# A change to a kernel

A Trainium2 kernel in raw Bass. Each change is traced through the code before it is run; then its result is given, and at the end why.

## The inputs

From the reference program:

~~~python
kernel_name = 'mk_decoder_postln_d2_seqx_r8_3a38f2'
~~~

The reference program's inputs, by name, type and shape:

~~~text
x: float32 [16, 64, 512]
ctx_4096: float32 [16, 64, 512]
mask_1x1xSxS2_ff0: float32 [1, 1, 64, 64]
L0_attn_wq: float32 [4096, 512]
L0_attn_wk: float32 [1024, 512]
L0_attn_wv: float32 [1024, 512]
L0_attn_wo: float32 [512, 4096]
L0_xattn_Wq: float32 [512, 64]
L0_xattn_Wkv: float32 [1024, 64]
L0_xattn_Wout: float32 [64, 512]
L0_xattn_b_out: float32 [64]
L0_xattn_g: float32 [1, 64, 1]
L0_ffn_gate_q: int32 [1792, 512]
L0_ffn_gate_s: float32 [1792, 4]
L0_ffn_up_q: int32 [1792, 512]
L0_ffn_up_s: float32 [1792, 4]
L0_ffn_down_q: int32 [512, 1792]
L0_ffn_down_s: float32 [512, 14]
L1_attn_w_qkv: float32 [512, 6144]
L1_attn_w_o: float32 [4096, 512]
L1_xattn_q_proj_w: float32 [4096, 512]
L1_xattn_k_proj_w: float32 [1024, 512]
L1_xattn_v_proj_w: float32 [1024, 512]
L1_xattn_o_proj_w: float32 [512, 4096]
L1_xattn_q_norm_w: float32 [128]
L1_xattn_k_norm_w: float32 [128]
L1_ffn_W_base: float32 [512, 512]
L1_ffn_b_base: float32 [512]
L1_ffn_W_gate: float32 [8, 512]
L1_ffn_W_thr: float32 [512]
L1_ffn_b_thr: float32 [1]
L1_ffn_A_w: float32 [8, 16, 512]
L1_ffn_B_w: float32 [8, 512, 16]
~~~

## The kernel

This version passes the check below. Parts that the changes do not touch are left out, as marked.

~~~python
from contextlib import ExitStack
import concourse.bass as bass
from concourse import mybir
F32 = mybir.dt.float32
F32R = mybir.dt.float32r
I32 = mybir.dt.int32
ALU = mybir.AluOpType
ACT = mybir.ActivationFunctionType
AX_X = mybir.AxisListType.X
P = 128
B, S, DM = 16, 64, 512
TOK = B * S
NT = TOK // P
KT = DM // P
NKV, G, HD = 8, 4, 128
HALF = TOK // 2
# ... lines 17 to 19 left out
FI = 1792
FSTEP = 256
NF = FI // FSTEP
E_, R_ = 8, 16
GC = E_ * R_ + E_ + 2
NEG = -1.0e30
def wait(eng, sem, n):
    if isinstance(n, int) and n <= 0:
        return
    eng.wait_ge(sem, n)
def carry_waits(eng, waits_passed):
    eng.sem_inc(waits_passed, 1)
def units(rms):
# ... lines 33 to 79 left out
def program(nc, a):
    with ExitStack() as ctx:
# ... lines 82 to 86 left out
        xTh = keep("xTh", [P, KT, TOK], F32R)
        xTl = keep("xTl", [P, KT, TOK], F32R)
        cTh = keep("cTh", [P, KT, TOK], F32R)
        cTl = keep("cTl", [P, KT, TOK], F32R)
        ident = keep("ident", [P, P])
# ... lines 92 to 97 left out
        banks = ctx.enter_context(nc.psum_tensor("banks", [P, 8 * 512], F32))
        pb = [banks[:, i * 512:(i + 1) * 512] for i in range(8)]
# ... lines 100 to 103 left out
            def sb(name, shape, dt=F32):
                return sa.enter_context(nc.sbuf_tensor(name, shape, dt))
# ... lines 106 to 143 left out
            def sb(name, shape, dt=F32):
                return sx.enter_context(nc.sbuf_tensor(name, shape, dt))
# ... lines 146 to 182 left out
        with ExitStack() as sf:
            def sb(name, shape, dt=F32):
                return sf.enter_context(nc.sbuf_tensor(name, shape, dt))
            f_q = sb("f_q", [P, 3, 1024], I32)
            f_s = sb("f_s", [P, 3, 1024])
            f_sg = sb("f_sg", [P, 2, HALF])
            f_w = sb("f_w", [P, 3, 1024])
            f_wh = sb("f_wh", [P, 3, 1024], F32R)
            f_wl = sb("f_wl", [P, 3, 1024], F32R)
            f_it = sb("f_it", [P, 2, HALF])
# ... lines 193 to 198 stand in the diff
            NGW = KT * DM + KT * GC + DM
            GW = (NGW + 127) // 128 * 128
            g_raw = sb("g_raw", [P, GW])
            g_h = sb("g_h", [P, GW], F32R)
            g_l = sb("g_l", [P, GW], F32R)
            g_bb = sb("g_bb", [P, DM])
            g_bt = sb("g_bt", [P, 1])
            g_hid = sb("g_hid", [P, NT, E_ * R_])
            g_lg = sb("g_lg", [P, NT, E_ + 2])
# ... lines 208 to 220 left out
        def f32(ap):
            return ap.bitcast(F32)
# ... lines 223 to 227 left out
        def xtile(t):
            return X[:, t * DM:(t + 1) * DM] if isinstance(t, int) else X[:, bass.ds(t * DM, DM)]
        const_in = sem("const_in")
        const_set = sem("const_set")
        pool_passed = sem("pool_passed")
# ... lines 233 to 261 left out
        ld_o = [sem(f"ld_o{c}") for c in range(4)]
        ld_b = sem("ld_b")
        pt_in = [sem(f"pt_in{n}") for n in range(2)]
        pq_out = sem("pq_out")
        turned = nc.dram_tensor("turned", (2, P, 512), F32, kind="Internal").ap()
        xs = {n: sem("x_" + n) for n in (
            "w0", "w1", "w2", "wneg", "wsp", "wos", "woc", "u", "u_out", "bm", "bc", "cin", "ctin0", "ctin1", "xhi", "xsp", "chi",
            "csp", "k", "kneg", "kexp", "kt", "ekt", "g", "gt", "m", "krz", "mr", "q", "qmax", "qsub", "qexp",
# ... lines 270 to 275 stand in the diff
        def stage_end(name):
            return {"attn0": (A["x_added"], 64), "xattn0": (xs["xcp"], 8), "ffn0": (fs["add"], NF * NT),
                    "attn1": (A["x_added"], 128), "xattn1": (A["x_added"], 192)}[name]
        def dve_norm_stats(dve, name, t, src):
            n = 8 * LN_NORMS[name]
            nc.vector.bn_stats(st6[:, t, :], src).then_inc(ln_bn, 1)
            dve.wait_ge(ln_bn, 2 * (n + t) + 1)
            nc.vector.bn_aggr(mv[:, t, :], st6[:, t, :]).then_inc(ln_bn, 1)
            dve.wait_ge(ln_bn, 2 * (n + t) + 2)
            nc.vector.tensor_scalar(var_eps[:, t:t + 1], mv[:, t, 1:2], EPS, None, ALU.add).then_inc(ln_stat, 1)
# ... lines 286 to 290 left out
        def dve_normalise(dve, name, t, src, dst):
            dve.wait_ge(ln_rstd, 8 * LN_NORMS[name] + t + 1)
            nc.vector.tensor_scalar(dst, src, mv[:, t, 0:1], rstd[:, t:t + 1],
                                    ALU.subtract, ALU.mult).then_inc(ln_done, 1)
        def pe_transpose_tile(pe, name, t, bank, free):
# ... lines 296 to 298 left out
            for k in range(KT):
                last = nc.tensor.transpose(bank[:, k * P:(k + 1) * P], X[:, t * DM + k * P:t * DM + (k + 1) * P],
                                           ident[:, :])
            last.then_inc(xt_done, 1)
        def act_transpose_tile(act, name, t, bank):
            n = 8 * XT_NORMS[name]
            act.wait_ge(xt_done, n + t + 1)
            nc.scalar.activation(xTh[:, :, t * P:(t + 1) * P], bank[:, :].rearrange("p (k n) -> p k n", k=KT),
                                 ACT.Copy).then_inc(xt_hi, 1)
        def dve_transpose_tile(dve, name, t, bank):
            n = 8 * XT_NORMS[name]
            dve.wait_ge(xt_hi, n + t + 1)
            nc.vector.tensor_tensor(xTl[:, :, t * P:(t + 1) * P], bank[:, :].rearrange("p (k n) -> p k n", k=KT),
                                    f32(xTh[:, :, t * P:(t + 1) * P]), ALU.subtract).then_inc(xt_ready, 1)
        class Stage:
            def __init__(self, name, index, rms, before, w_in, w_out, bias_in, per_head_bias, scale):
                self.name, self.index, self.rms, self.before = name, index, rms, before
                self.w_in, self.w_out, self.bias_in = w_in, w_out, bias_in
                self.per_head_bias, self.scale = per_head_bias, scale
                self.units = units(rms)
# ... lines 319 to 325 left out
            def chunk_of(self, u):
                kind, g, _ = self.units[u]
# ... lines 328 to 334 left out
            def need(self, eng, name, n):
                if isinstance(n, int) and n <= 0:
# ... lines 337 to 347 left out
        def pt_wait(eng, st, i, pair, more):
            wait(eng, pt_in[pair % 2], 16 * (16 * st.index + 2 * i + pair // 2 + more))
        def late_bank(st, t):
            return pb[2 * (t % 2) + 2] if st.name == "attn1" else pb[t % 2]
        def input_quarter(n):
            half, k = n // 2, 2 * (n % 2)
            cols = slice(half * HALF, (half + 1) * HALF)
# ... lines 355 to 360 left out
        def sp_attention(sp, st):
# ... lines 362 to 390 left out
            elif st.before:
                sp.wait_ge(*stage_end(st.before))
            if st.name == "attn0":
                load_w(0, 0, 0)
                for n in range(4):
                    dst, src = input_quarter(n)
                    sp.dma_start(dst, src).then_inc(xr_in[n], 16)
                    if n == 1:
                        load_w(0, 1, 1)
                sp.dma_start(ident[:, :], a["ident"]).then_inc(const_in, 16)
# ... lines 401 to 412 left out
            def step(i, before, more):
                first, second = (1, 2) if st.rms else (0, 1)
                for c in range(5):
                    if more:
                        if c < 4:
                            st.need(sp, "wo_ready", 4 * (i - 1) + c + 1)
                        else:
                            st.need(sp, "w_ready", 6 * i + 6)
                        load_w(i + 1, c, c)
                    if before and c in (1, 3) and not st.rms:
                        move_out(i - 1, 2 + c // 2)
                    if before and c in (2, 4) and not st.rms:
                        move_in(i - 1, 1 + c // 2)
                if before and st.rms:
                    for pair in (2, 3):
                        move_out(i - 1, pair)
                        move_in(i - 1, pair)
                for c in range(4):
                    if more:
                        st.need(sp, "w_ready", 6 * (i + 1) + c + 1)
                    else:
                        st.need(sp, "wo_ready", 4 * (i - 1) + c + 1)
                    load_o(i, c, c)
                    if c in (second, second + 1):
                        move_in(i, c - second)
                    if c in (first, second):
                        move_out(i, c - first)
                if more:
                    load_bias(i + 1)
                    st.need(sp, "w_ready", 6 * (i + 1) + 5)
                    load_w(i + 1, 5, 4)
# ... lines 444 to 452 left out
        def pe_unit(pe, st, i, u):
# ... lines 454 to 463 left out
            if kind != "kv":
                cols = slice(n * HALF, (n + 1) * HALF)
# ... lines 466 to 477 left out
        def pe_attention(pe, st):
            def scores(i, pair):
# ... lines 480 to 483 left out
                for c in range(2):
                    for m in range(4):
                        col = pair * 2 * P + m * S
# ... lines 487 to 515 left out
            def probs_v(i, pair):
# ... lines 517 to 520 left out
                for t in range(2):
                    cols = slice(t * G * S, (t + 1) * G * S)
# ... lines 523 to 592 left out
        def act_attention(act, st):
            def unit(i, u):
# ... lines 595 to 611 left out
                if kind == "q":
                    nc.scalar.activation(q_sb[:, :, g * S:(g + 1) * S], bank[:, :].rearrange("p (c s) -> p c s", c=8),
                                         ACT.Copy).then_inc(A["q_free" if st.rms else "proj_free"], 1)
                else:
                    dst = k_sb[:, n * HALF:(n + 1) * HALF] if kind == "k" else \
                        vst[:, 4 * n:4 * n + 4, :].rearrange("p t d -> p (t d)")
                    nc.scalar.activation(dst, bank[:, :], ACT.Copy).then_inc(A["proj_free"], 1)
            def k_scale(i, n):
                st.need(act, "kt_done", 2 * i + n + 1)
                st.need(act, "kf_ready", 1)
                nc.scalar.activation(k_sb[:, n * HALF:(n + 1) * HALF], pb[3][:, :], ACT.Copy,
                                     scale=kfac[:, 0:1]).then_inc(A["kt_ready"], 1)
# ... lines 624 to 690 left out
        def dve_attention(dve, st):
# ... lines 692 to 803 left out
            def order(group):
                if st.rms:
                    return group
                both = []
# ... lines 808 to 875 left out
        def pool_attention(pool, st):
# ... lines 877 to 897 left out
            def step(i, before, more):
                if st.rms:
                    if before:
                        q_root(i - 1, 3)
                    for n in range(3):
                        k_root(i, n)
                    if before:
                        normalise(i - 1, 2)
                    if more:
                        pool_split_chunk(pool, st, i + 1, 0)
                        pool_split_chunk(pool, st, i + 1, 1)
                    split_v(i, 0)
                    k_root(i, 3)
                    if before:
                        normalise(i - 1, 3)
                    q_root(i, 0)
                    q_root(i, 1)
                    split_v(i, 1)
                    normalise(i, 0)
                    if more:
                        pool_split_chunk(pool, st, i + 1, 2)
                    normalise(i, 1)
                    if more:
                        pool_split_chunk(pool, st, i + 1, 3)
                    q_root(i, 2)
                    if more:
                        pool_split_chunk(pool, st, i + 1, 4)
                        pool_split_chunk(pool, st, i + 1, 5)
                else:
                    if before:
                        normalise(i - 1, 2)
                        normalise(i - 1, 3)
                    if more:
                        pool_split_chunk(pool, st, i + 1, 0)
                    normalise(i, 0)
                    if more:
                        pool_split_chunk(pool, st, i + 1, 1)
                    normalise(i, 1)
                    if more:
                        for c in range(2, 6):
                            pool_split_chunk(pool, st, i + 1, c)
# ... lines 939 to 1010 left out
        def x_run(eng, order, event, after=None):
# ... lines 1012 to 1027 left out
        def pe_xattn_setup(pe):
# ... lines 1029 to 1036 left out
            pe.wait_ge(xs["w2"], 32)
            pe.wait_ge(A["s_out"], 32)
            nc.tensor.matmul(pb[2][:, 0:1], x_blk[:, :], x_bg[:, 0:1], start=True, stop=True).then_inc(xs["bm"], 1)
        def pe_xattn(pe):
            pe.wait_ge(xs["wsp"], 1)
            pe.wait_ge(xs["u_out"], 1)
            def key_rows(s, q):
# ... lines 1044 to 1046 left out
                cols = slice(s * P, (s + 1) * P)
# ... lines 1048 to 1054 left out
            def query_rows(s, q):
# ... lines 1056 to 1061 left out
                cols = slice(s * P, (s + 1) * P)
# ... lines 1063 to 1069 left out
            def event(kind, u, q):
# ... lines 1071 to 1117 left out
                elif kind == "VAR":
                    wait(pe, xs["osq"], q + 1)
# ... lines 1120 to 1146 left out
        def act_xattn_setup(act, part):
            if part == 0:
                act.wait_ge(xs["w0"], 16)
                nc.scalar.activation(x_wraw[:, 1, :], x_wraw[:, 1, :], ACT.Copy, scale=-1.0).then_inc(xs["wneg"], 1)
                act.wait_ge(xs["wneg"], 1)
                nc.scalar.activation(x_wh[:, :, :], x_wraw[:, :, :], ACT.Copy).then_inc(xs["chi"], 1)
# ... lines 1153 to 1159 left out
            act.wait_ge(xs["cin"], 16)
            nc.scalar.activation(x_ch[:, :], x_craw[:, :], ACT.Copy).then_inc(xs["chi"], 1)
            act.wait_ge(ln_done, 1)
            nc.scalar.activation(x_xh[:, :], xtile(0), ACT.Copy).then_inc(xs["xhi"], 1)
        def act_xattn(act):
            act.wait_ge(xs["bc"], 1)
            def event(kind, u, q):
                b, s = u % 2, u // 2
                if kind == "xhi" and not (isinstance(q, int) and q == 0):
                    wait(act, xs["q"], 8 * q)
                    nc.scalar.activation(x_xh[:, :], xtile(q), ACT.Copy).then_inc(xs["xhi"], 1)
# ... lines 1171 to 1180 left out
                elif kind == "kc":
                    wait(act, xs["kt"], 8 * q + u + 1)
                    wait(act, xs["g"], q)
                    nc.scalar.activation(x_ekT[:, b, :, s * P:(s + 1) * P],
                                         XB["kt"][:, :].rearrange("p (n d) -> p n d", n=4), ACT.Copy).then_inc(xs["ekt"], 1)
                elif kind == "qc":
                    wait(act, xs["qt"], 8 * q + u + 1)
                    wait(act, xs["out"], q)
                    nc.scalar.activation(x_q[:, b, :, s * P:(s + 1) * P],
                                         XB["qt"][:, :].rearrange("p (h n) -> p h n", h=4), ACT.Copy).then_inc(xs["qcp"], 1)
                elif kind == "gt":
                    wait(act, xs["g"], q + 1)
                    wait(act, xs["m"], 2 * q)
                    nc.scalar.activation(x_gt[:, :], XB["gm"][:, :], ACT.Copy).then_inc(xs["gt"], 1)
# ... lines 1195 to 1198 left out
                elif kind == "sq":
                    wait(act, xs["out"], q + 1)
                    wait(act, xs["var"], q)
                    nc.scalar.activation(x_sq[:, :], XB["out"][:, :], ACT.Square, bias=x_bc[:, 0:1]).then_inc(xs["osq"], 1)
                elif kind == "xh":
                    wait(act, xt_done, q + 1)
                    cols = slice(q * P, q * P + P) if isinstance(q, int) else bass.ds(q * P, P)
                    nc.scalar.activation(xTh[:, :, cols], XB["gm"][:, :].rearrange("p (k n) -> p k n", k=KT),
                                         ACT.Copy).then_inc(xt_hi, 1)
# ... lines 1208 to 1214 left out
        def dve_xattn_setup(dve, part):
            if part == 0:
                dve.wait_ge(xs["w1"], 32)
                nc.vector.tensor_reduce(x_wos[:, :], x_wo[:, :, :], AX_X, ALU.add).then_inc(xs["wos"], 1)
                dve.wait_ge(xs["wos"], 1)
                nc.vector.scalar_tensor_tensor(
                    x_woc[:, :, :], x_wos[:, :].rearrange("p (k o) -> p k o", o=1).to_broadcast([P, 4, S]), -1.0 / S,
                    x_wo[:, :, :], ALU.mult, ALU.add).then_inc(xs["woc"], 1)
                return
            dve.wait_ge(xs["bm"], 1)
            nc.vector.tensor_tensor(x_bc[:, :], x_bg[:, 0:1], pb[2][:, 0:1], ALU.subtract).then_inc(xs["bc"], 1)
        def dve_xattn(dve):
            def event(kind, u, q):
# ... lines 1228 to 1236 left out
                elif kind == "qs":
                    wait(dve, xs["qmax"], 4 * q + u + 1)
                    wait(dve, xs["qn"], 8 * q + 2 * u - 2)
                    nc.vector.tensor_tensor(
                        heads, x_q2, x_qmx[:, u % 2, :].rearrange("p (h o) -> p h o", o=1).to_broadcast([P, 2 * XH, XD]),
                        ALU.subtract).then_inc(xs["qsub"], 1)
                elif kind == "sm":
                    wait(dve, xs["qexp"], 4 * q + u + 1)
                    nc.vector.tensor_reduce(x_qs[:, u % 2, :], heads, AX_X, ALU.add).then_inc(xs["qsum"], 1)
# ... lines 1246 to 1263 left out
                elif kind == "ve":
                    wait(dve, xs["var"], q + 1)
                    wait(dve, xs["pw"], q)
                    nc.vector.tensor_scalar(x_ve[:, :], XB["out"][:, 0:8], EPS, None, ALU.add).then_inc(xs["ve"], 1)
                elif kind == "y":
                    wait(dve, xs["br"], q + 1)
                    wait(dve, xs["r"], q)
                    nc.vector.scalar_tensor_tensor(x_y[:, :], x_oc[:, :], x_bg[:, 1:2], XB["out"][:, :], ALU.mult,
                                                   ALU.mult).then_inc(xs["y"], 1)
                elif kind == "bn":
# ... lines 1274 to 1276 left out
                    carry_waits(dve, dve_passed)
                    nc.vector.bn_aggr(mv[:, 0, :], st6[:, 0, :]).then_inc(ln_bn, 1)
                    dve.wait_ge(ln_bn, 2 * q + 18)
                    nc.vector.tensor_scalar(var_eps[:, 0:1], mv[:, 0, 1:2], EPS, None, ALU.add).then_inc(ln_stat, 1)
                elif kind == "xn":
# ... lines 1282 to 1284 left out
                    nc.vector.tensor_scalar(x_xn[:, :], x_r[:, :], mv[:, 0, 0:1], rstd[:, 0:1],
                                            ALU.subtract, ALU.mult).then_inc(ln_done, 1)
                elif kind == "xl":
                    dve.wait_ge(xt_hi, q + 1)
                    cols = slice(q * P, q * P + P) if isinstance(q, int) else bass.ds(q * P, P)
                    nc.vector.tensor_tensor(xTl[:, :, cols], XB["gm"][:, :].rearrange("p (k n) -> p k n", k=KT),
                                            f32(xTh[:, :, cols]), ALU.subtract).then_inc(xt_ready, 1)
            def after(kind, u, q):
                if kind == "m" and u == 1 and q == NT - 1:
                    dve.wait_ge(xs["kt"], 8 * NT)
                    dve.wait_ge(xs["qt"], 8 * NT)
                    for c in range(3):
                        dequantise(dve, 0, c)
            x_run(dve, X_DVE, event, after)
        def pool_xattn_setup(pool):
            pool.wait_ge(xs["chi"], 1)
            nc.gpsimd.tensor_tensor(x_wl[:, :, :], x_wraw[:, :, :], f32(x_wh[:, :, :]),
                                    ALU.subtract).then_inc(xs["wsp"], 1)
        def context_low(pool, q):
            wait(pool, xs["chi"], q + 2)
            nc.gpsimd.tensor_tensor(x_cl[:, :], x_craw[:, :], f32(x_ch[:, :]), ALU.subtract).then_inc(xs["csp"], 1)
        def input_low(pool, q):
            wait(pool, xs["xhi"], q + 1)
            nc.gpsimd.tensor_tensor(x_xl[:, :], xtile(q), f32(x_xh[:, :]), ALU.subtract).then_inc(xs["xsp"], 1)
        def pool_xattn(pool):
            pool.wait_ge(*stage_end("attn0"))
            def event(kind, u, q):
                b, s = u % 2, u // 2
                if kind == "chi" and not (isinstance(q, int) and q == 0):
                    wait(pool, xs["cin"], 16 * (q + 1))
                    wait(pool, xs["k"], 8 * q)
                    carry_waits(pool, pool_passed)
                    nc.gpsimd.tensor_scalar(x_ch[:, :], x_craw[:, :], 1.0, 0.0, ALU.mult, ALU.add).then_inc(xs["chi"], 1)
# ... lines 1318 to 1321 left out
                elif kind == "cl" and not (isinstance(q, int) and q == 0):
                    context_low(pool, q)
                elif kind == "xl" and not (isinstance(q, int) and q == 0):
                    input_low(pool, q)
                elif kind == "en":
                    wait(pool, xs["qrec"], 4 * q + s + 1)
                    wait(pool, xs["qt"], 8 * q + u - 3)
                    nc.gpsimd.tensor_tensor(
                        x_en[:, u % 4, :].rearrange("p (h d) -> p h d", h=XH),
                        x_e[:, u % 4, :].rearrange("p (h d) -> p h d", h=XH),
                        x_qr[:, s % 2, XH * b:XH * b + XH].rearrange("p (h o) -> p h o", o=1).to_broadcast([P, XH, XD]),
                        ALU.mult).then_inc(xs["qn"], 1)
                elif kind == "r":
                    wait(pool, xs["y"], q + 1)
                    wait(pool, ln_done, 8 + q)
                    nc.gpsimd.tensor_tensor(x_r[:, :], x_y[:, :], xtile(q), ALU.add).then_inc(xs["r"], 1)
# ... lines 1338 to 1340 left out
                elif kind == "cp":
                    wait(pool, ln_done, 8 + q + 1)
                    carry_waits(pool, pool_passed)
                    nc.gpsimd.tensor_copy(xtile(q), x_xn[:, :]).then_inc(xs["xcp"], 1)
            def after(kind, u, q):
                if kind == "cp" and q == NT - 2:
                    low_weight(pool, 0, 0)
                    low_weight(pool, 0, 1)
            x_run(pool, X_POOL, event, after)
# ... lines 1350 to 1382 stand in the diff
                            w = f_gate(m, which, k)
# ... lines 1384 to 1491 stand in the diff
                dve_norm_stats(dve, "ffn0", t, xtile(t))
                if t >= 1:
                    dve_normalise(dve, "ffn0", t - 1, xtile(t - 1), xtile(t - 1))
                if t >= 5:
                    dve_transpose_tile(dve, "ffn0", t - 5, pb[(t - 5) % 2])
            dve_normalise(dve, "ffn0", NT - 1, xtile(NT - 1), xtile(NT - 1))
# ... lines 1498 to 1506 stand in the diff
                cols = slice(n * HALF, (n + 1) * HALF)
# ... lines 1508 to 1542 stand in the diff
            [slice(k * DM, (k + 1) * DM) for k in range(KT)]
        def g_part(tile, k, what):
            if what == "base":
                return tile[:, k * DM:(k + 1) * DM]
            if what == "gate":
                return tile[:, KT * DM + k * GC:KT * DM + k * GC + 2 * P]
            return tile[:, KT * DM + KT * GC:NGW]
        def sp_ffn1(sp):
            sp.wait_ge(A["wo_ready"], 96)
            sp.dma_start(g_bb[:, :], a["g_bbase"].to_broadcast([P, DM])).then_inc(gs["in3"], 16)
            sp.dma_start(g_bt[:, :], a["g_bthr"].to_broadcast([P, 1])).then_inc(gs["in3"], 16)
# ... lines 1554 to 1563 left out
        def pool_split_ffn1(pool, n):
            cols = G_PARTS[n]
            pool.wait_ge(gs["in0"] if n == 0 else gs["in1"] if n == 1 else gs["in2"], 16)
            nc.gpsimd.tensor_scalar(g_h[:, cols], g_raw[:, cols], 1.0, 0.0, ALU.mult, ALU.add).then_inc(gs["hi"], 1)
            pool.wait_ge(gs["hi"], n + 1)
            nc.gpsimd.tensor_tensor(g_l[:, cols], g_raw[:, cols], f32(g_h[:, cols]),
                                    ALU.subtract).then_inc(gs["w"], 1)
        def pool_ffn1(pool):
            pool.wait_ge(gs["in3"], 32)
            for t in range(NT):
                pool.wait_ge(xt_done, 24 + t + 1)
                nc.gpsimd.tensor_tensor(xtile(t), xtile(t), g_bb[:, :], ALU.add).then_inc(gs["xb"], 1)
            for t in range(NT):
                pool_norm_root(pool, "ffn1", t)
        def dve_ffn1(dve):
# ... lines 1579 to 1583 left out
            def spread(per_tile, n):
                return per_tile.rearrange("p (t o) -> p t o", o=1).to_broadcast([P, NT, n])
            def route():
                link(nc.vector.tensor_reduce(g_mx[:, :], g_lg[:, :, 0:E_], AX_X, ALU.max))
                dve.wait_ge(gs["in3"], 32)
                nc.vector.tensor_scalar(g_e[:, :, E_:E_ + 2], g_lg[:, :, E_:E_ + 2], g_bt[:, 0:1], -1.0,
                                        ALU.add, ALU.mult)
                nc.vector.tensor_tensor(g_e[:, :, 0:E_], g_lg[:, :, 0:E_], spread(g_mx[:, :], E_),
                                        ALU.subtract).then_inc(gs["res"], 1)
                dve.wait_ge(gs["exp"], 1)
                nc.vector.tensor_scalar(g_sum[:, 1, :], g_e[:, :, E_], 1.0, None, ALU.add)
                link(nc.vector.tensor_reduce(g_sum[:, 0, :], g_e[:, :, 0:E_], AX_X, ALU.add))
                link(nc.vector.reciprocal(g_rec[:, :, :], g_sum[:, :, :]))
                link(nc.vector.tensor_tensor(g_ad[:, :, :], g_e[:, :, 0:E_], spread(g_rec[:, 0, :], E_), ALU.mult))
                link(nc.vector.scalar_tensor_tensor(g_w[:, :, :], spread(g_rec[:, 1, :], E_), -0.125,
                                                    g_ad[:, :, :], ALU.mult, ALU.add))
                link(nc.vector.tensor_scalar(g_w[:, :, :], g_w[:, :, :], 0.0, None, ALU.max))
                link(nc.vector.tensor_reduce(g_ws[:, 0, :], g_w[:, :, :], AX_X, ALU.add))
                link(nc.vector.tensor_scalar(g_ws[:, 1, :], g_ws[:, 0, :], 0.0, None, ALU.is_equal))
                link(nc.vector.tensor_tensor(g_ws[:, 0, :], g_ws[:, 0, :], g_ws[:, 1, :], ALU.add))
                link(nc.vector.reciprocal(g_wr[:, :], g_ws[:, 0, :]))
                link(nc.vector.tensor_tensor(g_wn[:, :, :], g_w[:, :, :], spread(g_wr[:, :], E_), ALU.mult))
            def weigh(n):
                rows = slice(4 * n, 4 * n + 4)
                dve.wait_ge(gs["hd"], 4 * n + 4)
                nc.vector.scalar_tensor_tensor(
# ... lines 1610 to 1612 left out
                    ALU.mult, ALU.mult).then_inc(gs["z"], 1)
            def low_z(n):
                dve.wait_ge(gs["zhi"], n + 1)
                nc.vector.tensor_tensor(g_zl[:, 4 * n:4 * n + 4, :], pb[6 + n][:, :].rearrange("p (t n) -> p t n", t=4),
                                        f32(g_zh[:, 4 * n:4 * n + 4, :]), ALU.subtract).then_inc(gs["zr"], 1)
# ... lines 1618 to 1642 left out
        def act_hidden(act, t):
            act.wait_ge(gs["ev"], t + 1)
            nc.scalar.activation(g_hid[:, t, :], GATE[t % 2][:, 0:E_ * R_], ACT.Copy).then_inc(gs["hd"], 1)
# ... lines 1646 to 1654 left out
        def pe_ffn1(pe):
# ... lines 1656 to 1666 left out
            def transpose(n):
                pe.wait_ge(gs["z"], n + 1)
                for m in range(4):
                    last = nc.tensor.transpose(pb[6 + n][:, m * P:(m + 1) * P], g_z[:, 4 * n + m, :], ident[:, :])
                last.then_inc(gs["zt"], 1)
            def experts(t):
                pe.wait_ge(gs["zr"], t // 4 + 1)
                mm3(pb[t][:, :], (g_zh[:, t, :], g_zl[:, t, :]),
                    (g_part(g_h, 0, "up"), g_part(g_l, 0, "up")), False, True).then_inc(gs["p2"], 1)
# ... lines 1676 to 1692 left out
        def act_ffn1(act):
# ... lines 1694 to 1697 left out
            for n in range(2):
                act.wait_ge(gs["zt"], n + 1)
                nc.scalar.activation(g_zh[:, 4 * n:4 * n + 4, :], pb[6 + n][:, :].rearrange("p (t n) -> p t n", t=4),
                                     ACT.Copy).then_inc(gs["zhi"], 1)
# ... lines 1702 to 1719 left out
        def _(act):
            for n in range(4):
                act.wait_ge(xr_in[n], 16)
                nc.scalar.activation(input_split(xTh, n), input_quarter(n)[0], ACT.Copy).then_inc(x0_hi, 1)
# ... lines 1724 to 1730 left out
        def _(dve):
            for n in range(4):
                dve.wait_ge(x0_hi, n + 1)
                nc.vector.tensor_tensor(input_split(xTl, n), input_quarter(n)[0], f32(input_split(xTh, n)),
                                        ALU.subtract).then_inc(x0_ready, 1)
# ... lines 1736 to 1752 left out
def kernel(**inputs):
# ... lines 1754 to 1757 left out
    def col(w):
        return w.T.reshape(-1, P, w.shape[0]).transpose(1, 0, 2)
    def chunks(wq, wk, wv, order):
# ... lines 1761 to 1763 left out
        parts = {"q": q, "k": k, "v": w}
# ... lines 1765 to 1777 left out
    gu = np.stack([gq, uq]).transpose(3, 4, 2, 0, 1, 5).reshape(NF, 2, P, 1024)
    dq = v["L0_ffn_down_q"].T.reshape(NF, 1, 2, P, DM).transpose(0, 1, 3, 2, 4).reshape(NF, 1, P, 1024)
    f_q = np.concatenate([gu, dq], axis=1)
    sc = lambda s: s.T.reshape(KT, NF, 2, P)
    gus = np.stack([sc(v["L0_ffn_gate_s"]), sc(v["L0_ffn_up_s"])]).transpose(2, 3, 0, 1, 4).reshape(NF, 2, 1024)
    ds = v["L0_ffn_down_s"].T.reshape(NF, 1, 1024)
    f_s = np.concatenate([gus, ds], axis=1)
# ... lines 1785 to 1792 left out
    gate = np.concatenate([v["L1_ffn_A_w"].reshape(E_ * R_, DM), v["L1_ffn_W_gate"], v["L1_ffn_W_thr"][None],
                           np.zeros((1, DM), np.float32)], axis=0)
    up = v["L1_ffn_B_w"].transpose(0, 2, 1).reshape(E_ * R_, DM)
# ... lines 1796 to 1834 left out
~~~

## The check

Each version is built for the chip and then run in the instruction-level simulator with its race detector on. The run must end, and the outputs must be finite and agree with the reference within bounds. A version can fail by a data race, a semaphore race, a deadlock, NaN or inf, wrong values, a read of memory that it has not written, or a refusal by the build. The simulator fills memory that was never written with NaN and refuses most reads of bytes that still belong to an earlier tile. The race detector takes semaphore waits and drains, with what follows from them, as order. Queue order serves between TensorE's matmuls and transposes, except in the row-tile case below; on another engine it does not order a compute instruction's write after an earlier compute instruction's read, whatever the distance. It also counts as data races, when nothing orders them, two engines on one PSUM bank and 32-partition quadrant, reads included; two matmuls from different row tiles of one tiling mode into one bank and quadrant; and two Pool instructions in which different Q7 cores both read or both write the same 16 partitions, the cores being counted from each operand's start partition. A wait on an engine's compute instruction covers its earlier compute instructions. Most reads of SBUF or PSUM bytes last written under another tensor's name are refused, padding included.

## Change 1, to the kernel above

~~~diff
--- before.py
+++ after.py
@@ -193,6 +193,9 @@
             f_ih = sb("f_ih", [P, 2, TOK], F32R)
             f_il = sb("f_il", [P, 2, TOK], F32R)
             f_c = sb("f_c", [P, 2, TOK])
+            f_t = sb("f_t", [P, 2, 4, HALF])
+            f_sr = sb("f_sr", [P, P])
+            f_sc = sb("f_sc", [P, NF * 16])
         with ExitStack() as sg:
             def sb(name, shape, dt=F32):
                 return sg.enter_context(nc.sbuf_tensor(name, shape, dt))
@@ -270,6 +273,8 @@
             "qsum", "qrec", "qn", "qt", "qcp", "out", "oc", "osq", "var", "ve", "pw", "br", "y", "r", "xcp")}
         fs = {n: sem("f_" + n) for n in (
             "in0", "in1", "in2", "dq", "whi", "w", "gu", "sg", "it", "ihi", "i", "dn", "add", "cin", "chi", "c")}
+        for n, earlier in (("part", "osq"), ("both", "y"), ("all", "r")):
+            fs[n] = xs[earlier]
         gs = {n: sem("g_" + n) for n in (
             "in0", "in1", "in2", "in3", "hi", "w", "p1", "ev", "hd", "ch", "exp", "z", "zt", "zhi", "zr", "p2", "res", "xb",
             "out")}
@@ -1350,33 +1355,48 @@
         def sp_ffn0(sp):
             def load(i):
                 for c in range(3):
-                    wait(sp, fs["dq"], 3 * (i - 1) + c + 1)
-                    q, s = a["f_q"], a["f_s"]
-                    if isinstance(i, int):
-                        q, s = q[i, c], s[i:i + 1, c].to_broadcast([P, 1024])
+                    if c == 2 or i < 2:
+                        wait(sp, fs["dq"], 3 * i + c - 2 if i < 2 else 4 + i - 1)
                     else:
-                        q = q[bass.ds(i, 1), c].rearrange("o p n -> p (o n)")
-                        s = s[bass.ds(i, 1), c].to_broadcast([P, 1024])
-                    sp.dma_start(f_q[:, c, :], q).then_inc(fs[f"in{c}"], 16)
-                    sp.dma_start(f_s[:, c, :], s).then_inc(fs[f"in{c}"], 16)
+                        wait(sp, fs["whi"], 3 * (i - 1) + c + 1)
+                    sp.dma_start(f_q[:, c, :], a["f_q"][i, c]).then_inc(fs[f"in{c}"], 16)
+                    if c == 2 or i == 0:
+                        sp.dma_start(f_s[:, c, :], a["f_s"][i:i + 1, c].to_broadcast([P, 1024])).then_inc(fs[f"in{c}"], 16)
             sp.wait_ge(xs["k"], 64)
             sp.wait_ge(xs["q"], 64)
             load(0)
             load(1)
             sp.wait_ge(*stage_end("xattn0"))
+            for i in range(NF):
+                sp.dma_start(f_sr[16 * i:16 * i + 16, :], a["f_s"][i, 0:2].rearrange("m (r o) -> (m r) o", r=8)
+                             ).then_inc(xs["w2"], 16)
             sp.dma_start(f_c[:, :, :], a["ctxT"][:, 0:2, :]).then_inc(fs["cin"], 16)
-            sp.wait_ge(fs["c"], 2)
-            sp.dma_start(f_c[:, :, :], a["ctxT"][:, 2:4, :]).then_inc(fs["cin"], 16)
-            with sp.Fori(2, NF) as i:
+            for i in range(2, NF):
                 load(i)
+                if i == 3:
+                    sp.wait_ge(fs["c"], 2)
+                    sp.dma_start(f_c[:, :, :], a["ctxT"][:, 2:4, :]).then_inc(fs["cin"], 16)
         def f_gate(m, which, k):
             return slice((which * KT + k) * P, (which * KT + k + 1) * P)
+        F_BANKS = (0, 1, 2, 3, 6, 7)
+        F_DOWN = ((f_wh[:, 2], f_wl[:, 2]), (f_wl[:, 0], f_wl[:, 1]))
+        def f_nth(i, u):
+            return 4 * (i - 1) + u
+        def f_bank(i, u, p):
+            return pb[F_BANKS[(8 * f_nth(i, u) + p) % 6]]
+        def f_product(i, u, p):
+            return 6 + 8 * f_nth(i, u) + p
+        def f_scale(i, u, which, k):
+            col = 16 * i + 8 * (u % 2) + 4 * which + k
+            return f_sc[:, col:col + 1]
+        def f_part(u, j):
+            return f_t[:, u % 2, j, :]
         def pe_ffn0(pe, first_half):
-            def step(i, units):
+            def first_step(units):
                 for u in units:
                     n, m = u // 2, u % 2
-                    wait(pe, fs["w"], 3 * i + m + 1)
-                    wait(pe, fs["it"], 4 * i + u - 1)
+                    wait(pe, fs["w"], m + 1)
+                    wait(pe, fs["it"], u - 1)
                     cols = slice(n * HALF, (n + 1) * HALF)
                     for which in range(2):
                         for k in range(KT):
@@ -1384,108 +1404,163 @@
                             last = mm3(pb[2 * which + u % 2][:, :], (f_wh[:, m, w], f_wl[:, m, w]),
                                        (xTh[:, k, cols], xTl[:, k, cols]), k == 0, k == KT - 1)
                     last.then_inc(fs["gu"], 1)
+            def groups(i, u):
+                n, m = u // 2, u % 2
+                cols = slice(n * HALF, (n + 1) * HALF)
+                pe.wait_ge(fs["whi"], 3 * i + m + 1)
+                for p in range(8):
+                    before = 8 * f_nth(i, u) + p - 6
+                    if before >= 0:
+                        pe.wait_ge(*((fs["both"], NT + before // 2 + 1) if p % 2 else (fs["part"], NT + before // 2 + 1)))
+                    elif p == 0:
+                        pe.wait_ge(fs["it"], 4)
+                        pe.wait_ge(fs["dq"], 4)
+                    w = f_gate(m, p // 4, p % 4)
+                    nc.tensor.matmul(f_bank(i, u, p)[:, :], f_wh[:, m, w], xTh[:, p % 4, cols], start=True, stop=False)
+                    nc.tensor.matmul(f_bank(i, u, p)[:, :], f_wh[:, m, w], xTl[:, p % 4, cols], start=False,
+                                     stop=True).then_inc(fs["gu"], 1)
             def down(i, tiles):
+                d_h, d_l = F_DOWN[i % 2]
                 for t in tiles:
-                    wait(pe, fs["w"], 3 * i + 3)
+                    wait(pe, fs["w"], 3 + i)
                     wait(pe, fs["i"], 4 * i + (2 if t < 4 else 4))
                     wait(pe, fs["add"], 8 * i + t - 1)
                     for m in range(2):
                         h = slice(t * P, (t + 1) * P)
                         w = slice(m * DM, (m + 1) * DM)
                         last = mm3(pb[4 + t % 2][:, :], (f_ih[:, m, h], f_il[:, m, h]),
-                                   (f_wh[:, 2, w], f_wl[:, 2, w]), m == 0, m == 1)
+                                   (d_h[:, w], d_l[:, w]), m == 0, m == 1)
                     last.then_inc(fs["dn"], 1)
             if first_half:
-                step(0, [0, 1])
+                first_step([0, 1])
                 return
             pe.wait_ge(xt_ready, 8)
-            step(0, [2, 3])
-            down(0, range(4))
-            with pe.Fori(1, NF) as i:
-                step(i, [0, 1])
-                down(i - 1, range(4, NT))
-                step(i, [2, 3])
-                down(i, range(4))
+            first_step([2, 3])
+            pe.wait_ge(xs["w2"], 32 + 16 * NF)
+            nc.tensor.transpose(pb[7][:, 0:NF * 16], f_sr[0:NF * 16, :], ident[0:NF * 16, 0:NF * 16]).then_inc(fs["gu"], 1)
+            down(0, (0, 1))
+            for i in range(1, NF):
+                groups(i, 0)
+                down(i - 1, (2, 3))
+                groups(i, 1)
+                down(i - 1, (4, 5))
+                groups(i, 2)
+                down(i - 1, (6, 7))
+                groups(i, 3)
+                down(i, (0, 1))
+            down(NF - 1, (2, 3))
             for t in range(4, NT):
                 down(NF - 1, [t])
                 pe_transpose_tile(pe, "ffn0", t - 4, pb[t % 2], (fs["it"], 4 * NF))
             for t in range(4, NT):
                 pe_transpose_tile(pe, "ffn0", t, pb[t % 2], (fs["it"], 4 * NF))
         def high_weight(act, i, c):
-            wait(act, fs["dq"], 3 * i + c + 1)
-            if c < 2:
-                wait(act, fs["gu"], 4 * (i - 1) + 3 + c)
-            else:
-                wait(act, fs["dn"], 8 * i)
-            nc.scalar.activation(f_wh[:, c, :], f_w[:, c, :], ACT.Copy).then_inc(fs["whi"], 1)
+            wait(act, fs["dq"], c + 1 if i == 0 else 4 + i)
+            if c == 2:
+                wait(act, fs["dn"], 8 * (i - 1))
+            dst = F_DOWN[i % 2][0] if c == 2 else f_wh[:, c, :]
+            nc.scalar.activation(dst, f_w[:, c, :], ACT.Copy).then_inc(fs["whi"], 1)
         def act_ffn0(act):
             def silu(i, u):
-                wait(act, fs["gu"], 4 * i + u + 1)
+                if i == 0:
+                    act.wait_ge(fs["gu"], u + 1)
+                    gate = pb[u % 2][:, :]
+                else:
+                    act.wait_ge(fs["all"], NT + 2 * f_nth(i, u) + 1)
+                    gate = f_part(u, 0)
                 wait(act, fs["it"], 4 * i + u - 1)
-                nc.scalar.activation(f_sg[:, u % 2, :], pb[u % 2][:, :], ACT.Silu).then_inc(fs["sg"], 1)
+                nc.scalar.activation(f_sg[:, u % 2, :], gate, ACT.Silu).then_inc(fs["sg"], 1)
             def high_hidden(i, u):
                 n, m = u // 2, u % 2
                 wait(act, fs["it"], 4 * i + u + 1)
                 wait(act, fs["dn"], 8 * (i - 1) + 4 * n + 4)
                 nc.scalar.activation(f_ih[:, m, n * HALF:(n + 1) * HALF], f_it[:, u % 2, :],
                                      ACT.Copy).then_inc(fs["ihi"], 1)
-            def step(i, before, more):
-                silu(i, 0)
-                silu(i, 1)
-                high_hidden(i, 0)
-                if before:
-                    high_weight(act, i, 2)
-                silu(i, 2)
-                high_hidden(i, 1)
-                if more:
-                    high_weight(act, i + 1, 0)
-                silu(i, 3)
-                high_hidden(i, 2)
-                high_hidden(i, 3)
-                if more:
-                    high_weight(act, i + 1, 1)
-            step(0, False, True)
-            with act.Fori(1, NF - 1) as i:
-                step(i, True, True)
-            step(NF - 1, True, False)
+            def integers(i, m):
+                act.wait_ge(fs[f"in{m}"], 32 + 16 * i)
+                act.wait_ge(fs["gu"], 3 + m if i == 1 else f_product(i - 1, 2 + m, 7))
+                nc.scalar.activation(f_wh[:, m, :], f_q[:, m, :], ACT.Copy).then_inc(fs["whi"], 1)
+            def parts(i, u, js):
+                for j in js:
+                    act.wait_ge(fs["gu"], f_product(i, u, 2 * j))
+                    if j == 0:
+                        act.wait_ge(fs["dq"], 4)
+                        act.wait_ge(fs["it"], 4 * i + u - 1)
+                    nc.scalar.activation(f_part(u, j), f_bank(i, u, 2 * j)[:, :], ACT.Copy,
+                                         scale=f_scale(i, u, j // 2, 2 * (j % 2))).then_inc(fs["part"], 1)
+            silu(0, 0)
+            silu(0, 1)
+            high_hidden(0, 0)
+            silu(0, 2)
+            high_hidden(0, 1)
+            integers(1, 0)
+            silu(0, 3)
+            high_hidden(0, 2)
+            high_hidden(0, 3)
+            integers(1, 1)
+            for i in range(1, NF):
+                for u in range(4):
+                    parts(i, u, (0, 1))
+                    if (i, u) != (1, 0):
+                        high_hidden(i - (u == 0), (u - 1) % 4)
+                    parts(i, u, (2, 3))
+                    silu(i, u)
+                    if u == 0 and i > 1:
+                        integers(i, 1)
+                    if u == 1:
+                        high_weight(act, i, 2)
+                    if u == 3 and i < NF - 1:
+                        integers(i + 1, 0)
+            high_hidden(NF - 1, 3)
             for t in range(NT):
                 act_transpose_tile(act, "ffn0", t, pb[t % 2])
         def dequantise(dve, i, c):
-            wait(dve, fs[f"in{c}"], 32 * (i + 1))
-            wait(dve, fs["w"], 3 * (i - 1) + c + 1)
+            dve.wait_ge(fs[f"in{c}"], 32 * (i + 1))
+            if i > 0:
+                dve.wait_ge(fs["w"], 2 + i)
             nc.vector.tensor_tensor(f_w[:, c, :], f_q[:, c, :], f_s[:, c, :], ALU.mult).then_inc(fs["dq"], 1)
         def dve_ffn0(dve):
             def hidden(i, u):
                 wait(dve, fs["sg"], 4 * i + u + 1)
                 wait(dve, fs["i"], 4 * i + u - 1)
-                nc.vector.tensor_tensor(f_it[:, u % 2, :], pb[2 + u % 2][:, :], f_sg[:, u % 2, :],
-                                        ALU.mult).then_inc(fs["it"], 1)
+                up = pb[2 + u % 2][:, :]
+                if i > 0:
+                    dve.wait_ge(fs["all"], NT + 2 * f_nth(i, u) + 2)
+                    up = f_part(u, 2)
+                nc.vector.tensor_tensor(f_it[:, u % 2, :], up, f_sg[:, u % 2, :], ALU.mult).then_inc(fs["it"], 1)
             def add(i, t):
                 wait(dve, fs["dn"], 8 * i + t + 1)
                 wait(dve, fs["add"], 8 * (i - 1) + t + 1 if t < 4 else 8 * i + 4)
                 nc.vector.tensor_tensor(xtile(t), pb[4 + t % 2][:, :], xtile(t), ALU.add).then_inc(fs["add"], 1)
-            def step(i, before, more):
-                hidden(i, 0)
-                hidden(i, 1)
-                if before:
-                    for t in range(4, NT):
-                        add(i - 1, t)
-                hidden(i, 2)
-                if more:
-                    dequantise(dve, i + 1, 0)
-                hidden(i, 3)
-                if not more:
-                    return
-                for t in range(4):
-                    add(i, t)
-                    if t == 1:
-                        dequantise(dve, i + 1, 1)
-                dequantise(dve, i + 1, 2)
+            def parts(i, u):
+                for j in range(4):
+                    dve.wait_ge(fs["gu"], f_product(i, u, 2 * j + 1))
+                    dve.wait_ge(fs["part"], NT + 4 * f_nth(i, u) + j + 1)
+                    nc.vector.scalar_tensor_tensor(f_part(u, j), f_bank(i, u, 2 * j + 1)[:, :],
+                                                   f_scale(i, u, j // 2, 2 * (j % 2) + 1), f_part(u, j), ALU.mult,
+                                                   ALU.add).then_inc(fs["both"], 1)
             dve.wait_ge(xs["xcp"], 8)
-            step(0, False, True)
-            with dve.Fori(1, NF - 1) as i:
-                step(i, True, True)
-            step(NF - 1, True, False)
+            for u in range(4):
+                hidden(0, u)
+            dve.wait_ge(fs["gu"], 5)
+            nc.vector.tensor_copy(f_sc[:, :], pb[7][:, 0:NF * 16]).then_inc(fs["dq"], 1)
+            dve.wait_ge(fs["dq"], 4)
+            add(0, 0)
+            add(0, 1)
+            for i in range(1, NF):
+                for u in range(4):
+                    parts(i, u)
+                    if u == 0:
+                        dequantise(dve, i, 2)
+                    if u < 3:
+                        add(i - 1, 2 * u + 2)
+                    elif i < NF - 1:
+                        add(i, 0)
+                    hidden(i, u)
+                    if u < 3:
+                        add(i - 1, 2 * u + 3)
+                    elif i < NF - 1:
+                        add(i, 1)
             for t in range(NT):
                 add(NF - 1, t)
                 wait(dve, fs["add"], 8 * (NF - 1) + t + 1)
@@ -1498,9 +1573,9 @@
             for t in range(3, NT):
                 dve_transpose_tile(dve, "ffn0", t, pb[t % 2])
         def low_weight(pool, i, c):
-            wait(pool, fs["whi"], 3 * i + c + 1)
-            nc.gpsimd.tensor_tensor(f_wl[:, c, :], f_w[:, c, :], f32(f_wh[:, c, :]),
-                                    ALU.subtract).then_inc(fs["w"], 1)
+            pool.wait_ge(fs["whi"], c + 1 if i == 0 else 3 * i + 3)
+            w_h, w_l = F_DOWN[i % 2] if c == 2 else (f_wh[:, c, :], f_wl[:, c, :])
+            nc.gpsimd.tensor_tensor(w_l, f_w[:, c, :], f32(w_h), ALU.subtract).then_inc(fs["w"], 1)
         def pool_ffn0(pool):
             def low_hidden(i, u):
                 n, m = u // 2, u % 2
@@ -1508,35 +1583,29 @@
                 wait(pool, fs["ihi"], 4 * i + u + 1)
                 nc.gpsimd.tensor_tensor(f_il[:, m, cols], f_it[:, u % 2, :], f32(f_ih[:, m, cols]),
                                         ALU.subtract).then_inc(fs["i"], 1)
-            def split_context(h):
-                pool.wait_ge(fs["cin"], 16 * (h + 1))
-                for m in range(2):
-                    k = 2 * h + m
-                    carry_waits(pool, pool_passed)
-                    nc.gpsimd.tensor_scalar(cTh[:, k, :], f_c[:, m, :], 1.0, 0.0, ALU.mult,
-                                            ALU.add).then_inc(fs["chi"], 1)
-                    pool.wait_ge(fs["chi"], k + 1)
-                    nc.gpsimd.tensor_tensor(cTl[:, k, :], f_c[:, m, :], f32(cTh[:, k, :]),
-                                            ALU.subtract).then_inc(fs["c"], 1)
-            def step(i, before, more):
-                low_hidden(i, 0)
-                low_hidden(i, 1)
-                if before:
-                    low_weight(pool, i, 2)
-                low_hidden(i, 2)
-                if more:
-                    low_weight(pool, i + 1, 0)
-                low_hidden(i, 3)
-                if more:
-                    low_weight(pool, i + 1, 1)
+            def split_context(k):
+                pool.wait_ge(fs["cin"], 16 * (k // 2 + 1))
+                carry_waits(pool, pool_passed)
+                nc.gpsimd.tensor_scalar(cTh[:, k, :], f_c[:, k % 2, :], 1.0, 0.0, ALU.mult, ALU.add).then_inc(fs["chi"], 1)
+                pool.wait_ge(fs["chi"], k + 1)
+                nc.gpsimd.tensor_tensor(cTl[:, k, :], f_c[:, k % 2, :], f32(cTh[:, k, :]), ALU.subtract).then_inc(fs["c"], 1)
+            def total(i, u, which):
+                pool.wait_ge(fs["both"], NT + 4 * f_nth(i, u) + 2 * which + 2)
+                nc.gpsimd.tensor_tensor(f_part(u, 2 * which), f_part(u, 2 * which), f_part(u, 2 * which + 1),
+                                        ALU.add).then_inc(fs["all"], 1)
             pool.wait_ge(xs["out"], NT)
             low_weight(pool, 0, 2)
-            step(0, False, True)
-            split_context(0)
-            split_context(1)
-            with pool.Fori(1, NF - 1) as i:
-                step(i, True, True)
-            step(NF - 1, True, False)
+            for u in range(4):
+                low_hidden(0, u)
+            for i in range(1, NF):
+                for u in range(4):
+                    total(i, u, 0)
+                    total(i, u, 1)
+                    low_hidden(i, u)
+                    if u == 1:
+                        low_weight(pool, i, 2)
+                    if u == 3 and 1 <= i <= KT:
+                        split_context(i - 1)
             for t in range(NT):
                 pool_norm_root(pool, "ffn0", t)
         G_PARTS = [slice(KT * DM, KT * DM + KT * GC), slice(KT * DM + KT * GC, NGW)] + \
~~~

### Trace

1. Hunks in order.
 - Allocation: `f_t` (16384 B per partition), `f_sr` (512 B), `f_sc` (448 B).
 - Semaphores: `part`/`both`/`all` alias `osq`/`y`/`r`.
 - `sp_ffn0`: gate/up scales load only for i=0. Seven `f_sr` DMAs are added on `w2`, the loop is unrolled, and the second `f_c` load moves to i=3.
 - PE: `first_step`, a scale transpose into `pb[7]`, `groups` over banks 0,1,2,3,6,7, and `down` reading `F_DOWN`.
 - ACT: `integers`, `parts`, new order. DVE: `parts`, the `f_sc` copy, new order. Pool: `total`, with `split_context` spread out.

2. Space. The printed sf buffers total 94208 B and become 111552 B. The four xT/cT tensors, X and ident add 82432 B, giving 193984 B. About 208 KiB (212992 B) is usable. Lines 92 to 97 are left out, so the full total and the overlay with the other scopes cannot be formed.

3. Do the alias bases hold? `osq`, `y` and `r` each rise once per q on ACT, DVE and Pool, so they end at NT=8. The new increments come from the same three engines, and the new waits use NT plus a count. `w2` stood at 32, and PE waits for 32+112=144. All seven DMAs are needed for that value, and SP issues them after `xcp` 8. The bases are consistent.

4. Scale path. `f_sr` rows 16i+8m+4which+k hold `f_s[i,m]` in 128-column rows, because the host layout is (NF, m, which, KT, P). Rows 0..111 are written and `f_sr[0:NF * 16, :]` reads exactly those. The transpose gives [128,112], and `f_sc` is filled over all 112 columns. `f_scale` uses col 16i+8(u%2)+4which+k, which is the same order. The scale belongs to the output feature, which is the product's PSUM partition. Product p=2j has which=j//2 and k=2(j%2); p=2j+1 has k one higher. The values match.

5. Is `pb[7]` or `pb[6]` still read by xattn? PE passes `xt_ready` 8 and `w2` 144 (hence `xcp` 8) before writing. The DVE copy waits `gu` 5: four units plus the transpose. `groups(1,0)` waits `it` 4 and `dq` 4, so banks 0..3 have been consumed and bank 7 copied.

6. Bank rotation. Product n reuses the bank of n-6. At (1,0), p=6 has before=0 and waits `part` 9, the first ACT read; p=7 has before=1 and waits `both` 9. At (1,1), p=0 is n=8, before=2, `part` 10, which is ACT part j=1. At (6,3), p=7 is n=191, before=185, `both` 8+93=101. That is the DVE read of product 185 (185//2=92, count 93). Even products always land on banks 0,2,6 for ACT and odd ones on 1,3,7 for DVE, so no two engines share a bank.

7. `gu` numbers: `f_product(1,0,0)`=6 follows the transpose's 5, and the last is 6+191=197. Increments are all from PE.

8. Loads. Can in0 reach 32 without `f_s`? load(1) c=0 waits `dq` 1, so load(0)'s pair has already been consumed. `integers(1,0)` waits 48, one DMA more. load(2) c=0 waits `whi` 4 and c=1 waits 5. ACT order makes `whi` 4 and 5 the integers of i=1, 6 the down weight, 7 and 8 those of i=2. c=2 waits `dq` 5 for i=2, exactly `dequantise(1,2)` (copy=4, then 4+i). `in2` 32(i+1) stays a pair per trip.

9. Weight overwrites. `integers(i,0)` waits for the end of `groups(i-1,2)` and `integers(i,1)` for `groups(i-1,3)`, the last readers of those slots. `high_weight(1,2)` writes `f_wl[:, 0]` with no dn wait. Could PE still read it in `first_step`? It waits `dq` 5, issued on DVE after `parts(1,0)`, which waited `gu` 7 and above; a wait on a PE instruction covers its earlier ones. `high_weight(2,2)` waits `dn` 8, all of `down(0)`. Low halves follow through `whi` 3i+3, `down` waits `w` 3+i, and `f_w[:, 2]` is rewritten only after `w` 2+i.

10. `f_t` reuse. `parts(i,u)` at j=0 waits `it` 4i+u-1, which is `hidden(i,u-2)`. That instruction waited both totals and `sg`, so the Pool reads, the silu read and the DVE read are all over. DVE waits `part` per j, Pool waits `both` +2which+2, silu waits `all` 2nth+1 and hidden 2nth+2. Each new read has a writer and a wait.

11. `f_ih`, `f_it`, `f_sg`. `high_hidden(i,u)` waits `dn` 8(i-1)+4n+4; `hidden` waits `i` 4i+u-1; silu waits `it`. These bounds cover the last readers.

12. Deadlock, middle trip i=2.
 - PE `groups(2,0)` needs `whi` 7 from ACT at (1,3), which waited only `groups(1,2)`.
 - DVE `add(1,2)` needs dn 11, from `down(1,(2,3))` right after `groups(2,0)`. That needs `add` 10, made by `add(1,0)`,`add(1,1)` at (1,3).
 - ACT `high_hidden(1,3)` at (2,0) needs dn 8, already there; it frees `low_hidden(1,3)` and so `down(1,(4,5))`.
 - `integers(2,1)` follows silu(2,0), which needs no PE work after `groups(2,0)`; PE needs it for `groups(2,1)`.
 - DVE `add(2,0)` before `hidden(2,3)` needs `down(2,0)`, hence `i` 10 and `w` 5. Pool supplies both by u=1, once ACT slot (2,2) has run `high_hidden(2,1)`.
 No cycle appears.

13. Context. `split_context(0..3)` run at the ends of i=1..4. SP waits `c` 2 after load(3), so load(4) is held until the end of Pool's trip 2. Trip 3 already has its loads, and `cin` 32 arrives before it is needed at the end of trip 3. `f_c` is overwritten only after the `c` 2 wait.

14. Tail. DVE skips `add(6,0)`,`add(6,1)` in the loop and makes all eight afterwards. `down(6,(2,3))` waits `add` 49 and 50. The closing transposes into banks 0 and 1 wait `it` 28, which covers every bank read. Stage end stays `add` 56, after every `f_t` read.

15. Operands. ACT Copy with a per-partition scale appears in `k_scale`. `scalar_tensor_tensor` has one PSUM tensor, one SBUF tensor and a pointer scalar at partition 0, so only one PSUM input. Pool touches SBUF only. ACT reading int32 `f_q` is new; the Trainium skill describes fp32 internal compute and does not say more for this case. Outputs feeding matmuls are typed F32R.

16. Weighing: no fault is found in the printed lines. The riskiest new access is the down weight placed in `f_wl[:, 0]`, closed by `wait(act, fs["dq"], c + 1 if i == 0 else 4 + i)` behind `parts(1,0)`. What remains is unseen SBUF space or overlay and the int32 ACT input. The forecast is a pass.

Verdict before the run: it passes the check (chance of passing: 80 in 100).

### Result

The version passed the check. It also gave the right result on a Trainium2 chip.

## Why change 1 passed

A near version failed with a data race:

~~~text
PsumBankConflict: PSUM bank conflict (core 0): PE WRITE(banks) and the earlier Activation READ(banks) both use PSUM bank 0, partitions 0-31, and nothing orders them: the earlier instruction is Activation instruction #567 and engine PE is only synchronized with Activation instructions through #565.
Prior Instruction I-10132 : ACT Activation wait:S[f_gu]>=18 out=[dt.float32@f_t_set+3072:[[4096, 128], [1, 512]]] in=[dt.float32@banks_set:[[4096, 128], [1, 512]], 0, dt.float32@f_sc_set+28:[[112, 128], [1, 1]], 0] func=ActivationFunctionType.Copy  update:S[x_osq]++1
[cut]
~~~

From that version to this one (the hunks that bear on the fault; 2 others are left out):

~~~diff
--- before.py
+++ after.py
@@ -1372,16 +1372,17 @@
                              ).then_inc(xs["w2"], 16)
             sp.dma_start(f_c[:, :, :], a["ctxT"][:, 0:2, :]).then_inc(fs["cin"], 16)
-            sp.wait_ge(fs["c"], 2)
-            sp.dma_start(f_c[:, :, :], a["ctxT"][:, 2:4, :]).then_inc(fs["cin"], 16)
             for i in range(2, NF):
                 load(i)
+                if i == 3:
+                    sp.wait_ge(fs["c"], 2)
+                    sp.dma_start(f_c[:, :, :], a["ctxT"][:, 2:4, :]).then_inc(fs["cin"], 16)
         def f_gate(m, which, k):
             return slice((which * KT + k) * P, (which * KT + k + 1) * P)
-        F_BANKS = ((0, 1, 2, 3, 6, 7, 0, 1), (2, 3, 6, 7, 0, 1, 2, 3))
+        F_BANKS = (0, 1, 2, 3, 6, 7)
         F_DOWN = ((f_wh[:, 2], f_wl[:, 2]), (f_wl[:, 0], f_wl[:, 1]))
-        def f_bank(u, p):
-            return pb[F_BANKS[u % 2][p]]
         def f_nth(i, u):
             return 4 * (i - 1) + u
+        def f_bank(i, u, p):
+            return pb[F_BANKS[(8 * f_nth(i, u) + p) % 6]]
         def f_product(i, u, p):
             return 6 + 8 * f_nth(i, u) + p
@@ -1416,6 +1417,6 @@
                         pe.wait_ge(fs["dq"], 4)
                     w = f_gate(m, p // 4, p % 4)
-                    nc.tensor.matmul(f_bank(u, p)[:, :], f_wh[:, m, w], xTh[:, p % 4, cols], start=True, stop=False)
-                    nc.tensor.matmul(f_bank(u, p)[:, :], f_wh[:, m, w], xTl[:, p % 4, cols], start=False,
+                    nc.tensor.matmul(f_bank(i, u, p)[:, :], f_wh[:, m, w], xTh[:, p % 4, cols], start=True, stop=False)
+                    nc.tensor.matmul(f_bank(i, u, p)[:, :], f_wh[:, m, w], xTl[:, p % 4, cols], start=False,
                                      stop=True).then_inc(fs["gu"], 1)
             def down(i, tiles):
@@ -1486,5 +1487,5 @@
                         act.wait_ge(fs["dq"], 4)
                         act.wait_ge(fs["it"], 4 * i + u - 1)
-                    nc.scalar.activation(f_part(u, j), f_bank(u, 2 * j)[:, :], ACT.Copy,
+                    nc.scalar.activation(f_part(u, j), f_bank(i, u, 2 * j)[:, :], ACT.Copy,
                                          scale=f_scale(i, u, j // 2, 2 * (j % 2))).then_inc(fs["part"], 1)
             silu(0, 0)
@@ -1536,5 +1537,5 @@
                     dve.wait_ge(fs["gu"], f_product(i, u, 2 * j + 1))
                     dve.wait_ge(fs["part"], NT + 4 * f_nth(i, u) + j + 1)
-                    nc.vector.scalar_tensor_tensor(f_part(u, j), f_bank(u, 2 * j + 1)[:, :],
+                    nc.vector.scalar_tensor_tensor(f_part(u, j), f_bank(i, u, 2 * j + 1)[:, :],
                                                    f_scale(i, u, j // 2, 2 * (j % 2) + 1), f_part(u, j), ALU.mult,
                                                    ALU.add).then_inc(fs["both"], 1)
~~~

The easiest place to break is reuse of the six PSUM banks. Before product n, `groups` waits only for the reader of product n-6 (`before = 8 * f_nth(i, u) + p - 6`). That is enough only if the last user of the same bank is product n-6 or an earlier one. `pb[F_BANKS[(8 * f_nth(i, u) + p) % 6]]` makes it so for every n. Each unit has eight products, which is not a multiple of six, so the start must move from unit to unit.

The near version restarted its table every second unit. Product 16, unit (1,2) with p=0, went back to bank 0, whose last user was product 12 in unit (1,1). The printed ACT read is product 12: `f_product(1,1,4)` is 18, its scale is column 28, and `f_part(1,2)` lies at 3072. PE had waited `part` 8+6=14, the read of product 10. Product 12's read is the next one, `part` 15. That fits the message's synchronisation through #565 and not #567; the printed part of the message does not name the PE instruction, but product 16 is the one product that waits `part` 14, and it writes bank 0. In the passing version product 16 goes to bank 6, last used by product 10.

The rule against unordered use of one bank and quadrant comes from the check and the message; the Trainium skill's PSUM page also describes the collision as a hardware error. The near version on a chip: not run.

The trace in hindsight. The forecast was right. Step 6 decided it: it recounted the n-6 waits and the modulo-six rotation, including `part` 10 for product 8 and `both` 101 for product 191. One phrase there is false: "so no two engines share a bank". PE writes all six banks; only ACT (0, 2, 6) and DVE (1, 3, 7) are kept apart, and PE is ordered against each by the `part` and `both` waits. The other recounted numbers hold. In step 12, "which waited only `groups(1,2)`" is too strong: `integers(2,0)` also waits `in0` 64 and stands behind `silu(1,3)` in the ACT order; the passing run shows that neither closes a cycle. Step 2 left the SBUF total open because lines were left out, and step 15 left ACT's int32 read of `f_q` open; the build, the simulator pass and the correct chip run settle both for this kernel. Step 14 rested partly on the left-out start of `pe_transpose_tile`.

To carry over. When PSUM banks rotate and the wait covers the product a fixed number back, check that the last user of each bank is that product across unit boundaries too, above all when the products per unit are not a multiple of the number of banks.
